# A change to a kernel

A Trainium2 kernel in Tile for eight cores. Each change is traced through the code before it is run; then its result is given, and at the end why.

## The inputs

From the reference program:

~~~python
kernel_name = 'mk_conv_preact_d1_conv_nchw128_1e71f8'
~~~

The reference program's inputs, by name, type and shape, before any split over the cores:

~~~text
x: bfloat16 [1, 128, 224, 224]
L0_conv_b_rel_table: bfloat16 [169, 4]
L0_conv_b_qkv_w: bfloat16 [384, 128]
L0_conv_b_proj_w: bfloat16 [128, 128]
L0_conv_b_proj_b: bfloat16 [128]
L0_conv_b_ln_g: bfloat16 [128]
L0_conv_b_ln_b: bfloat16 [128]
L0_conv_b_fc1_w: bfloat16 [512, 128]
L0_conv_b_fc1_b: bfloat16 [512]
L0_conv_b_fc2_w: bfloat16 [128, 512]
L0_conv_b_fc2_b: bfloat16 [128]
L0_conv_g_rel_table: bfloat16 [3969, 4]
L0_conv_g_qkv_w: bfloat16 [384, 128]
L0_conv_g_proj_w: bfloat16 [128, 128]
L0_conv_g_proj_b: bfloat16 [128]
L0_conv_g_ln_g: bfloat16 [128]
L0_conv_g_ln_b: bfloat16 [128]
L0_conv_g_fc1_w: bfloat16 [512, 128]
L0_conv_g_fc1_b: bfloat16 [512]
L0_conv_g_fc2_w: bfloat16 [128, 512]
L0_conv_g_fc2_b: bfloat16 [128]
~~~

## The kernel

This version passes the check below. Parts that the changes do not touch are left out, as marked.

~~~python
import numpy as np
import concourse.bass as bass
from concourse import mybir
BF = mybir.dt.bfloat16
F32 = mybir.dt.float32
AF = mybir.ActivationFunctionType
OP = mybir.AluOpType
ET = mybir.EngineType
ALL = [list(range(8))]
SQ = float(np.sqrt(32.0))
NF = 6272
SH = 25.0
LIM = 60.0
def input_shard_spec():
    return {}
def kernel(tc, ins, outs):
    nc = tc.nc
    act, vec, pool, pe, sp = nc.scalar, nc.vector, nc.gpsimd, nc.tensor, nc.sync
    pid = nc.partition_id()
    act.preload_act_table_set("natural_log_exp_and_others")
    W = {k[8:]: v for k, v in ins.items() if k != "x"}
    xf = ins["x"][:, :, :, :].rearrange("o c h w -> (o c) (h w)")
    xu = xf.rearrange("p (c u) -> p c u", u=392)
    of = outs[0][:, :, :, :].rearrange("o c h w -> (o c) (h w)")
# ... lines 25 to 39 left out
    cdat = np.concatenate([eye, eye - 1.0 / 128, np.tile(np.eye(32)[::-1], (4, 1)), np.ones((128, 32)),
# ... lines 41 to 43 left out
    Ts = nc.dram_tensor("Ts", [4 * 63 * 63], BF)
    G2 = [nc.dram_tensor(f"G2_{a}", [8, 128, 980], BF) for a in range(3)]
    KV = [nc.dram_tensor(f"KV_{a}", [8, 128, 3328], BF) for a in range(3)]
    open_pools = []
    def enter(cm):
        open_pools.append(cm)
        return cm.__enter__()
    cst = enter(tc.tile_pool(name="cst", bufs=1))
    S_pool = enter(tc.tile_pool(name="S", bufs=2, space=bass.MemoryType.PSUM))
    A_pool = enter(tc.tile_pool(name="A", bufs=2, space=bass.MemoryType.PSUM))
    M_pool = enter(tc.tile_pool(name="M", bufs=2, space=bass.MemoryType.PSUM))
    def mt():
        return M_pool.tile([128, 512], F32, name="mt")
    def at():
        return A_pool.tile([128, 512], F32, name="at")
    def st():
        return S_pool.tile([128, 2, 512], F32, name="st")
    cb = cst.tile([128, 1042], BF, name="cb")
    gr = cst.tile([128, 128], F32, name="gr")
# ... lines 63 to 67 left out
    ytp = enter(tc.tile_pool(name="ytp", bufs=1))
    wplc = tc.tile_pool(name="wpl", bufs=1)
# ... lines 70 to 72 left out
    eps5 = cst.tile([128, 1], F32, name="eps5")
    vec.memset(eps5[:], 1e-5)
    def load_w(pf, wp, q):
        wn = wp.tile([128, 3, 128], BF, name="wn" + pf)
        q.dma_start(out=wn[:], in_=W[pf + "_qkv_w"][:, :].rearrange("(j o) i -> o j i", j=3))
        pw = wp.tile([128, 128], BF, name="pw" + pf)
        q.dma_start(out=pw[:], in_=W[pf + "_proj_w"][:, :])
        f1 = wp.tile([128, 4, 128], BF, name="f1" + pf)
        q.dma_start(out=f1[:], in_=W[pf + "_fc1_w"][:, :].rearrange("(j e) i -> e j i", j=4))
        f2 = wp.tile([128, 512], BF, name="f2" + pf)
        q.dma_start(out=f2[:], in_=W[pf + "_fc2_w"][:, :])
        v = wp.tile([128, 4], BF, name="v" + pf)
        for i, n in enumerate(["_proj_b", "_ln_g", "_ln_b", "_fc2_b"]):
            q.dma_start(out=v[:, i:i + 1], in_=W[pf + n][:].rearrange("(p o) -> p o", o=1))
        b1 = wp.tile([128, 4], BF, name="b1" + pf)
        q.dma_start(out=b1[:], in_=W[pf + "_fc1_b"][:].rearrange("(j p) -> p j", j=4))
        return wn, pw, f1, f2, v, b1
    def prep(r, pf, wp, wn, pw, f1, f2, v, b1):
        ps = mt()
# ... lines 92 to 94 left out
        w4 = cst.tile([128, 4, 128], BF, name="w4" + pf)
# ... lines 96 to 98 left out
        ps = mt()
        for j in range(4):
            pe.matmul(ps[:, j * 128:(j + 1) * 128], f2[:, j * 128:(j + 1) * 128], ident, start=True, stop=True)
        w2t = wp.tile([128, 4, 128], BF, name="w2t" + pf)
        vec.tensor_copy(w2t[:], ps[:].rearrange("p (j f) -> p j f", j=4))
        yield
        ps = mt()
# ... lines 106 to 109 left out
        cbv = cst.tile([128, 1], F32, name="cbv" + pf)
        vec.tensor_copy(cbv[:], ps[:, 128:129])
        r["cb"] = cbv
        nhl = wp.tile([128, 2, 128], BF, name="nhl" + pf)
        mhl = cst.tile([128, 2, 128], BF, name="mhl" + pf)
        tf = wp.tile([128, 2, 128], F32, name="tf" + pf)
        vec.tensor_copy(tf[:, 0, :], ps[:, 0:128])
        gf = wp.tile([128, 4], F32, name="gf" + pf)
        vec.tensor_copy(gf[:], v[:])
        vec.tensor_scalar(out=tf[:, 1, :], in0=tf[:, 0, :], scalar1=gf[:, 1:2], scalar2=None, op0=OP.mult)
# ... lines 120 to 124 left out
        bc = wp.tile([128, 6, 128], BF, name="bc" + pf)
        on = wp.tile([128, 128], BF, name="on" + pf)
        vec.memset(on[:], 1.0)
        b1f = wp.tile([128, 4], F32, name="b1f" + pf)
# ... lines 129 to 137 left out
        cr = cst.tile([128, 128], F32, name="cr" + pf)
# ... lines 139 to 141 left out
    gs = cst.tile([128, 6], F32, name="gs")
# ... lines 143 to 146 left out
    one32 = cst.tile([128, 1], F32, name="one32")
    tiny = cst.tile([128, 1], F32, name="tiny")
    flg = cst.tile([128, 48], F32, name="flg")
    nbm = cst.tile([128, 1], F32, name="nbm")
    bex = cst.tile([128, 2], F32, name="bex")
    EB = [cst.tile([128, 4, 44, 32], BF, name="E1"), cst.tile([128, 4, 32, 32], BF, name="E2")]
    tn = wpl.tile([63, 63, 4], BF, name="tn")
    tt = wpl.tile([63, 4, 63], BF, name="tt")
    def load_weights():
        raww["b"] = load_w("b", wpl, act)
        act.dma_start(out=tn[:], in_=W["g_rel_table"][:, :].rearrange("(u v) h -> u v h", u=63))
        pool.tensor_copy(tt[:], tn[:].rearrange("u v h -> u h v"))
        raww["g"] = load_w("g", wpl, sp)
        sp.dma_start(out=Ts[:].rearrange("(h u v) -> u h v", h=4, u=63), in_=tt[:])
    def setup_b():
        vec.tensor_copy(one32[:], cb[:, 785:786])
        vec.memset(tiny[:], 1e-37)
        vec.memset(flg[:], 0.0)
        for _ in prep(wb, "b", wpl, *raww["b"]):
            pass
    def setup_g():
        yield from prep(wg, "g", wpl, *raww["g"])
        for nm in "qk":
            t = cst.tile([128, 2, 128], BF, name="wa" + nm)
# ... lines 171 to 176 left out
        bm = wpl.tile([63, 2], F32, name="bm")
        vec.tensor_reduce(out=bm[:, 0:1], in_=tt[:].rearrange("u h v -> u (h v)"), op=OP.max, axis=mybir.AxisListType.X)
        vec.tensor_reduce(out=bm[:, 1:2], in_=tt[:].rearrange("u h v -> u (h v)"), op=OP.min, axis=mybir.AxisListType.X)
        bmb = wpl.tile([63, 2, 128], BF, name="bmb")
# ... lines 181 to 186 left out
        vec.tensor_scalar(out=nbm[:], in0=bex[:, 0:1], scalar1=-1.0, scalar2=None, op0=OP.mult)
        yield
    def etab_load(s1r):
        raws = []
        for h in range(4):
            raw = s1r.tile([128, 60, 32], BF, name="ebraw", bufs=4)
            for r2 in range(4):
                sp.dma_start(out=raw[32 * r2:32 * r2 + 32, :, :], in_=bass.AP(Ts[:].tensor, h * 3969 + (3 - r2) * 63, [[1, 32], [63, 60], [1, 32]]))
            raws.append(raw)
        return raws
    def etab(s1r, h, raw):
        e = s1r.tile([128, 1920], BF, name="ebf", bufs=2)
        for c0 in range(0, 1920, 960):
            ps = st()
            for i in range(2):
                pe.matmul(ps[:, i, :480], flp4, raw[:].rearrange("p u j -> p (u j)")[:, c0 + 480 * i:c0 + 480 * i + 480], start=True, stop=True)
            act.activation(e[:, c0:c0 + 960].rearrange("p (i f) -> p i f", i=2), ps[:, :, :480], AF.Exp, bias=nbm[:])
            yield
        for j, (o, n) in enumerate(((half * 512, 1408), (pid * 128, 1024))):
            vec.tensor_copy(EB[j][:, h, :, :].rearrange("p u j -> p (u j)"), e[:, bass.ds(o, n)])
    def stage1(exact):
        y1c = tc.tile_pool(name="y1p", bufs=1)
        y1p = y1c.__enter__()
        Y1 = y1p.tile([128, 128, 49], BF, name="Y1")
        s1c = tc.tile_pool(name="s1", bufs=1)
        s1 = s1c.__enter__()
        s1rc = tc.tile_pool(name="s1r", bufs=3)
        s1r = s1rc.__enter__()
        xo = s1.tile([128, NF], BF, name="xo")
# ... lines 216 to 218 left out
        braw = s1.tile([128, 49, 4], BF, name="braw")
# ... lines 220 to 224 left out
        bt = s1.tile([128, 676], BF, name="bt")
        sp.dma_start(out=bt[:], in_=bass.AP(tb, 0, [[0, 128], [1, 676]]))
        if not exact:
            load_weights()
            stt = s1.tile([128, 16, vec.BN_STATS_DIM], F32, name="stt")
            for i in range(16):
                vec.bn_stats(stt[:, i, :], xo[:, i * 392:(i + 1) * 392])
            mv = s1.tile([128, 2], F32, name="mv")
            vec.bn_aggr(mv[:], stt[:])
            mine = s1.tile([128, 2], F32, name="mine")
            vec.tensor_copy(mine[:, 0:1], mv[:, 0:1])
            vec.scalar_tensor_tensor(out=mine[:, 1:2], in0=mv[:, 0:1], scalar=mv[:, 0:1], in1=mv[:, 1:2], op0=OP.mult, op1=OP.add)
            every = s1.tile([128, 8, 2], F32, name="every")
# ... lines 238 to 250 left out
        xn = s1.tile([128, NF + 512], BF, name="xn")
# ... lines 252 to 259 left out
        qT = s1.tile([128, NF + 512], BF, name="qT")
        pool.memset(qT[:, NF:], 0.0)
        kT = s1.tile([128, NF + 512], BF, name="kT")
        pool.memset(kT[:, NF:], 0.0)
        V1 = s1.tile([128, 64, 128], BF, name="V1")
        O1 = s1.tile([128, NF], BF, name="O1")
        chunks = [(i * 512, min(512, NF - i * 512)) for i in range(13)]
        def qk(c):
            c0, n = chunks[c]
            ps = mt()
            pe.matmul(ps[:, :n], wb["q"], xn[:, c0:c0 + n], start=True, stop=True)
            vec.tensor_scalar(out=qT[:, c0:c0 + n], in0=ps[:, :n], scalar1=SQ, scalar2=None, op0=OP.mult)
            ps = mt()
            pe.matmul(ps[:, :n], wb["k"], xn[:, c0:c0 + n], start=True, stop=True)
            act.copy(kT[:, c0:c0 + n], ps[:, :n])
            yield
# ... lines 276 to 290 left out
        def tail(c):
# ... lines 292 to 297 left out
            yc = s1r.tile([128, 512], BF, name="yc")
            act.activation(yc[:, :n], ps[:, :n], AF.Identity, bias=wb["cb"][:])
            sq = s1r.tile([128, 512], BF, name="sq")
# ... lines 301 to 306 left out
            rs = s1r.tile([128, 8], F32, name="rs")
# ... lines 308 to 317 left out
        Yt = ytp.tile([128, 20, 8, 49], BF, name="Yt")
        UA = 36
        NA, NB = 160 * UA, 160 * (49 - UA)
# ... lines 321 to 324 left out
        def send_a():
            for s in range(8):
                eng = (vec.tensor_copy, pool.tensor_copy)[s in (1, 4, 7)]
                eng(ysA[:, s], Y1[:, 18 * (s // 2):18 * (s // 2) + 20, 0:UA])
            with tc.collective(replica_groups=ALL, shared_outs=[yrA], sems=1) as cc:
                (s0,) = cc.sems
                cc.remote_dma_broadcast_einops(yrA, ysA.rearrange("p s c u -> p s (c u)"), remote_sem=s0, rearrange="R p S f -> S p R f")
                cc.wait_inc(s0, 16, acquire=[yrA])
# ... lines 333 to 349 left out
        if exact:
            B1 = s1.tile([128, 4, 8, 49], BF, name="B1")
            B1t = s1.tile([128, 4, 8, 49], BF, name="B1t")
# ... lines 353 to 359 left out
            for p in range(4):
                for hr in range(2):
                    av = [at(), at()]
                    sm = [mt(), mt()]
                    dm = []
                    for hp in range(2):
                        S = st()
# ... lines 367 to 375 left out
                        mx = s1r.tile([128, 16], BF, name="mx1")
                        vec.tensor_reduce(out=mx[:].rearrange("p (a i) -> p a i", a=2), in_=S[:, :, 0:392].rearrange("p a (i t) -> p a i t", t=49), op=OP.max, axis=mybir.AxisListType.X)
                        d = s1r.tile([128, 16, 49], BF, name="dm1")
                        vec.tensor_tensor(out=d[:], in0=mx[:].unsqueeze(2).to_broadcast([128, 16, 49]), in1=dl49.unsqueeze(1).to_broadcast([128, 16, 49]), op=OP.mult)
                        dm.append(d)
                    for hp in range(2):
                        S = st()
# ... lines 383 to 393 left out
                        P = s1r.tile([128, 2, 392], BF, name="P1")
                        act.activation(P[:], S[:, :, 0:392], AF.Exp)
                        for i in range(8):
                            for w in range(2):
                                for hh in range(2):
                                    h = 2 * hp + hh
                                    pe.matmul(av[w][32 * h:32 * h + 32, i * 49:(i + 1) * 49], V1[64 * w:64 * w + 49, p * 16 + hr * 8 + i, 32 * h:32 * h + 32],
                                              P[64 * w:64 * w + 49, hh, i * 49:(i + 1) * 49], start=True, stop=True, tile_position=(64 * w, 32 * h))
                        for w in range(2):
                            for hh in range(2):
                                h = 2 * hp + hh
                                pe.matmul(sm[w][32 * h:32 * h + 32, 0:392], ones[64 * w:64 * w + 49, :], P[64 * w:64 * w + 49, hh, :], start=True, stop=True,
                                          tile_position=(64 * w, 32 * h))
                    for w in range(2):
                        lr = s1r.tile([128, 392], F32, name="lr")
                        act.activation(lr[:], sm[w][:, 0:392], AF.Ln)
                        rr = s1r.tile([128, 392], F32, name="rr")
                        act.activation(rr[:], lr[:], AF.Exp, scale=-1.0)
                        dst = O1[:, p * 1568:(p + 1) * 1568].rearrange("c (t q) -> c t q", q=32)[:, :, 16 * hr + w:16 * hr + 16:2].rearrange("c t i -> c i t")
                        vec.tensor_tensor(out=dst, in0=av[w][:, 0:392].rearrange("c (i t) -> c i t", i=8),
                                          in1=rr[:].rearrange("c (i t) -> c i t", i=8), op=OP.mult)
            for c in range(13):
                for _ in tail(c):
                    pass
        else:
            bx = s1.tile([128, 2], F32, name="bx")
            vec.tensor_reduce(out=bx[:, 0:1], in_=bt[:], op=OP.max, axis=mybir.AxisListType.X)
            vec.tensor_reduce(out=bx[:, 1:2], in_=bt[:], op=OP.min, axis=mybir.AxisListType.X)
            vec.tensor_sub(flg[:, 32:33], bx[:, 0:1], bx[:, 1:2])
            nb1 = s1.tile([128, 1], F32, name="nb1")
            vec.tensor_scalar(out=nb1[:], in0=bx[:, 0:1], scalar1=-1.0, scalar2=None, op0=OP.mult)
            ps = mt()
            for w in range(2):
                pe.matmul(ps[64 * w:64 * w + 64, 0:196], flp[:, 0:64], braw[:].rearrange("p q h -> p (q h)"), start=True, stop=True, tile_position=(0, 64 * w))
            Eb = s1.tile([128, 4, 8, 49], BF, name="Eb")
            es = s1.tile([128, 196], BF, name="es")
# ... lines 430 to 432 left out
            acc = s1.tile([128, 392], F32, name="acc")
            pool.memset(acc[:], 0.0)
            Pst = {}
            def sc(n):
                p, hr, hp = n // 4, n // 2 % 2, n % 2
                S = st()
                for i in range(8):
                    if i == 4:
                        slot(n, 3)
                    for w in range(2):
                        b0 = p * 1568 + 16 * hr + 2 * i + w
# ... lines 444 to 447 left out
                P = s1r.tile([128, 2, 392], BF, name="P1", bufs=5)
# ... lines 449 to 451 left out
            def avn(n):
                p, q4 = n // 4, n % 4
                Ps = [Pst[n // 2 * 2], Pst[n // 2 * 2 + 1]]
                X = [at(), at()]
# ... lines 456 to 465 left out
                lr = s1r.tile([128, 2, 196], F32, name="lr", bufs=4)
                for w in range(2):
                    act.activation(lr[:, w, :], X[w][:, 196:392], AF.Ln, bias=tiny[:])
                rr = s1r.tile([128, 2, 196], BF, name="rr")
                act.activation(rr[:], lr[:], AF.Exp, scale=-1.0)
                for w in range(2):
                    dst = O1[:, p * 1568:(p + 1) * 1568].rearrange("c (t q) -> c t q", q=32)[:, :, 8 * q4 + w:8 * q4 + 8:2].rearrange("c t i -> c i t")
                    vec.tensor_tensor(out=dst, in0=X[w][:, 0:196].rearrange("c (i t) -> c i t", i=4),
                                      in1=rr[:, w, :].rearrange("c (i t) -> c i t", i=4), op=OP.mult)
                lf = lr[:].rearrange("p w q -> p (w q)")
                t = s1r.tile([128, 392], F32, name="lr4", bufs=2)
                pool.tensor_mul(t[:], lf, lf)
                pool.tensor_mul(t[:], t[:], t[:])
                pool.tensor_tensor(out=acc[:], in0=acc[:], in1=t[:], op=OP.add)
            jobs = []
            for c in range(4, 13):
                g0 = ((0, 1, 2, 3, 4, 5, 7, 8, 10)[c - 4])
                jobs.append([g0, (4 if c < 8 else 8 if c < 11 else 12) if g0 % 4 == 3 else g0 + 1, 1, qk(c)])
            for g in range(16):
                jobs.append([max(g - 1, 0), g + 1, 1, vg(g)])
            for c in range(13):
                b = min(c // 3, 3)
                jobs.append([4 * b + 6, 4 * b + 10, 4, tail(c)])
            jobs.append([1, 10, 7, setup_g()])
            for j in jobs:
                j.append(0.0)
            def slot(g, left):
                for j in sorted((j for j in jobs if j[0] <= g), key=lambda j: j[1]):
                    j[4] += j[2] / max((j[1] - g - 1) * 3 + left, 1)
                    while j[4] > 0.999 and j[2] > 0:
                        j[4] -= 1
                        j[2] -= 1
                        next(j[3], None)
                    if j[2] == 0:
                        for _ in j[3]:
                            pass
                        jobs.remove(j)
            with tc.manual_schedule(engines={ET.PE, ET.Activation, ET.DVE, ET.SP}):
                for c in range(4):
                    for _ in qk(c):
                        pass
                for n in range(16):
                    if n == 5:
                        raws.extend(etab_load(s1r))
                    sc(n)
                    slot(n, 2)
                    if n > 1:
                        avn(n - 2)
                    slot(n, 1)
                avn(14)
                slot(16, 1)
                avn(15)
                live = [j[3] for j in sorted(jobs, key=lambda j: j[1])]
                run, sent = [], False
                def etabs():
                    for h in range(4):
                        yield from etab(s1r, h, raws[h])
                et = etabs()
                while live or run:
                    if sent:
                        next(et, 0)
                    if not sent and len(live) + len(run) <= 4:
                        send_a()
                        sent = True
                    if live and len(run) < 3 and (sent or len(live) > 4):
                        run.append(live.pop(0))
                    run = [j for j in reversed(run) if next(j, 0) is None][::-1]
                vec.tensor_reduce(out=flg[:, 33:34], in_=acc[:], op=OP.max, axis=mybir.AxisListType.X)
                vec.tensor_scalar(out=flg[:, 33:34], in0=flg[:, 33:34], scalar1=LIM ** -3, scalar2=None, op0=OP.mult)
        if exact:
            send_a()
        send_b(() if exact else et)
        s1rc.__exit__(None, None, None)
        s1c.__exit__(None, None, None)
        y1c.__exit__(None, None, None)
        return Yt
    def stage2(exact, Yt0):
        pools2 = []
        def enter2(cm):
            pools2.append(cm)
            return cm.__enter__()
        kvp = enter2(tc.tile_pool(name="kvp", bufs=4))
        pp = enter2(tc.tile_pool(name="pp", bufs=7))
        p2 = enter2(tc.tile_pool(name="p2", bufs=1))
        kv1 = enter2(tc.tile_pool(name="kv1", bufs=2))
        rp = enter2(tc.tile_pool(name="rp", bufs=2))
        if exact:
            Wk = p2.tile([128, 47, 32], BF, name="Wk")
            Wk2 = p2.tile([128, 35, 32], BF, name="Wk2")
            Wq = p2.tile([128, 47, 32], BF, name="Wq")
            Wq2 = p2.tile([128, 35, 32], BF, name="Wq2")
            Wf = rp.tile([128, 63 * 32], BF, name="Wf", bufs=1)
# ... lines 558 to 561 left out
            Wg = rp.tile([128, 63 * 32], BF, name="Wg", bufs=1)
# ... lines 563 to 566 left out
        Yq1 = p2.tile([128, 3584], BF, name="Yq1")
        cxs = [p2.tile([128, 4, 2, 128], BF, name=f"cx{i}") for i in range(2)]
        if exact:
            for t in cxs:
                vec.memset(t[:], 0.0)
        Y0 = p2.tile([128, 7, 1024], BF, name="Y0")
# ... lines 573 to 578 left out
        vec.tensor_copy(yq1v[:, :, :, 0], yqv[:, :, :, 0])
        for b in range(1 if exact else 2, 7):
            for r in range(2):
                pool.tensor_copy(y0v[:, 16 * r:16 * r + 16, b], y0s[r][:, :, b])
        xr1 = zo1 = p2.tile([128, 128, 28], BF, name="zo1")
        O2 = p2.tile([128, 3584], BF, name="O2")
        rcv = Y0[:].rearrange("p b n -> p (b n)").rearrange("p (r f) -> p r f", r=8)
        DEL = (56, 168, 672)
# ... lines 587 to 591 left out
        def g_k(src, kt):
            for t in range(2):
                for hp in range(2):
                    ps = mt()
                    pe.matmul(ps[:], wa["k"][:, hp, :], src[:, 512 * t:512 * t + 512], start=True, stop=True)
                    if hp:
                        act.activation(kt[:, hp, t * 512:(t + 1) * 512], ps[:], AF.Identity, bias=one32[:])
                    else:
                        vec.tensor_scalar(out=kt[:, hp, t * 512:(t + 1) * 512], in0=ps[:], scalar1=one32[:], scalar2=None, op0=OP.add)
                yield
        def g_v(src, vt):
            for t in range(2):
                ps = mt()
                for j in range(4):
                    kb = 4 * t + j
                    pe.matmul(ps[:, j * 128:(j + 1) * 128], src[:, 128 * kb:128 * kb + 128], wg["v"], start=True, stop=True)
                dst, sr = vt[:, t * 4:t * 4 + 4, :], ps[:].rearrange("p (j f) -> p j f", j=4)
                if t:
                    vec.tensor_copy(dst, sr)
                else:
                    act.copy(dst, sr)
            yield
        def g_sq(kt):
            sq = rp.tile([128, 2, 1024], BF, name="ksq")
            vec.tensor_mul(sq[:], kt, kt)
            return sq
        def g_rep(kt, sq, rep):
            nb = rp.tile([128, 2, 1024], BF, name="knb")
            for t in range(2):
                for hp in range(2):
                    ps = mt()
                    pe.matmul(ps[:], blk64, sq[:, hp, t * 512:(t + 1) * 512], start=True, stop=True)
                    if hp:
                        act.copy(nb[:, hp, t * 512:(t + 1) * 512], ps[:])
                    else:
                        vec.tensor_copy(nb[:, hp, t * 512:(t + 1) * 512], ps[:])
                yield
            m = rp.tile([128, 2, 512], mybir.dt.uint16, name="kmask")
            r1 = sq[:, :, 0:512]
            vec.tensor_tensor(out=m[:], in0=nb[:, :, 0:512], in1=nb[:, :, 512:1024], op=OP.is_gt)
            vec.tensor_copy(r1, kt[:, :, 512:1024])
            yield
            vec.copy_predicated(r1, m[:], kt[:, :, 0:512])
            yield
            vec.tensor_tensor(out=nb[:, :, 0:512], in0=nb[:, :, 0:512], in1=nb[:, :, 512:1024], op=OP.max)
            yield
            src = r1
            for n, dst in ((256, sq[:, :, 512:768]), (128, rep)):
                vec.tensor_tensor(out=m[:, :, 0:n], in0=nb[:, :, 0:n], in1=nb[:, :, n:2 * n], op=OP.is_gt)
                vec.tensor_copy(dst, src[:, :, n:2 * n])
                if n > 128:
                    yield
                vec.copy_predicated(dst, m[:, :, 0:n], src[:, :, 0:n])
                yield
                if n > 128:
                    vec.tensor_tensor(out=nb[:, :, 0:n], in0=nb[:, :, 0:n], in1=nb[:, :, n:2 * n], op=OP.max)
                src = dst
            for _ in range(3):
                yield
        def g_shift(kt, rep, qa, n, qt, proj, wq):
            nb = n // 128
            cx = cxs[cxi[0] % 2]
            cxi[0] += 1
            for qb in range(0, nb, 1 if exact else 2):
                if exact:
                    mx = rp.tile([128, 4, 2], F32, name="mx2")
                    for h in range(4):
                        hp, hh = h // 2, h % 2
                        for t in range(2):
                            ps = mt()
                            for r1 in range(4):
                                o = (15 - 4 * qb - r1 + 16 * t if n == 512 else 3 - r1 + 16 * t) * 32
                                pe.matmul(ps[32 * r1:32 * r1 + 32, :], ident[32 * h:32 * h + 32, 32 * h:32 * h + 32], wq[32 * h:32 * h + 32, o:o + 512],
                                          start=True, stop=False, tile_position=(32 * h, 32 * r1))
                            pe.matmul(ps[:], qa[64 * hh:64 * hh + 64, hp, qb * 128:(qb + 1) * 128], kt[64 * hh:64 * hh + 64, hp, t * 512:(t + 1) * 512],
                                      start=False, stop=True, tile_position=(64 * hh, 0))
                            vec.tensor_reduce(out=mx[:, h, t:t + 1], in_=ps[:], op=OP.max, axis=mybir.AxisListType.X)
                    vec.tensor_tensor(out=mx[:, :, 0], in0=mx[:, :, 0], in1=mx[:, :, 1], op=OP.max)
                    vec.tensor_copy(cx[:, qb, :, 32:65:32], mx[:, :, 0].rearrange("p (a b) -> p a b", a=2))
                else:
                    nq = min(2, nb - qb)
                    pss = [mt(), mt()]
                    for i in range(nq):
                        for hp in range(2):
                            for hh in range(2):
                                o = (2 * i + hp) * 128
                                pe.matmul(pss[hh][:, o:o + 128], qa[64 * hh:64 * hh + 64, hp, (qb + i) * 128:(qb + i + 1) * 128],
                                          rep[64 * hh:64 * hh + 64, hp, :], start=True, stop=True, tile_position=(64 * hh, 0))
                    for hh in range(2):
                        vec.tensor_reduce(out=cx[:, qb:qb + nq, :, 32 + 32 * hh], in_=pss[hh][:, 0:256 * nq].rearrange("p (i a k) -> p i a k", a=2, k=128),
                                          op=OP.max, axis=mybir.AxisListType.X)
                yield
            if n == 512:
                yield
            for hp in range(2):
                if hp and n == 512:
                    yield
                ps = mt()
                for qb in range(nb):
                    pe.matmul(ps[:, qb * 128:(qb + 1) * 128], wa["q"][:, hp, :], proj(qb), start=True, stop=False)
                    pe.matmul(ps[:, qb * 128:(qb + 1) * 128], cx[:, qb, hp, :], nident, start=False, stop=True)
                act.copy(qt[:, hp, 0:n], ps[:, 0:n])
            yield
        def prep1(b):
            kt = kv1.tile([128, 2, 1024], BF, name="kt1")
            vt = kv1.tile([128, 8, 128], BF, name="vt1", bufs=3)
            qa = kv1.tile([128, 2, 512], BF, name="qa1")
            qt = kv1.tile([128, 2, 512], BF, name="qt1")
            yq = Yq1[:].rearrange("p (r j b) -> p r j b", r=16, j=32)[:, :, :, b]
            rep = kv1.tile([128, 2, 128], BF, name="rep1")
            yield from g_k(Y0[:, b, :], kt)
            if not exact:
                sq = g_sq(kt[:])
            for hp in range(2):
                ps = mt()
                pe.matmul(ps[:], wa["q"][:, hp, :], yq, start=True, stop=True)
                act.copy(qa[:, hp, :], ps[:])
            yield
            yield from g_v(Y0[:, b, :], vt)
            units1[b] = (kt, vt, qt)
            if not exact:
                yield from g_rep(kt[:], sq, rep[:])
                pass
            yield from g_shift(kt, rep, qa, 512, qt, lambda qb: yq[:, 4 * qb:4 * qb + 4, :], Wq[:].rearrange("p u j -> p (u j)") if exact else None)
        def prep1_first():
            kt = kv1.tile([128, 2, 1024], BF, name="kt1")
            vt = kv1.tile([128, 8, 128], BF, name="vt1", bufs=3)
            qa = kv1.tile([128, 2, 512], BF, name="qa1")
            qt = kv1.tile([128, 2, 512], BF, name="qt1")
            yq = yq1v[:, :, :, 0]
            rep = kv1.tile([128, 2, 128], BF, name="rep1")
            sq = rp.tile([128, 2, 1024], BF, name="ksq")
            nb = rp.tile([128, 2, 1024], BF, name="knb")
            m = rp.tile([128, 2, 512], mybir.dt.uint16, name="kmask")
            for t in range(2):
                S = st()
# ... lines 728 to 735 left out
            for t in range(2):
                for hp in range(2):
                    ps = mt() if t else at()
                    pe.matmul(ps[:], blk64, sq[:, hp, 512 * t:512 * t + 512], start=True, stop=True)
                    if t and not hp:
                        vec.tensor_copy(nb[:, hp, 512 * t:512 * t + 512], ps[:])
                    else:
                        act.copy(nb[:, hp, 512 * t:512 * t + 512], ps[:])
            S = st()
            for hp in range(2):
                pe.matmul(S[:, hp, :], wa["q"][:, hp, :], yq, start=True, stop=True)
            act.copy(qa[:], S[:])
            S = st()
            for kb in range(8):
# ... lines 750 to 752 left out
            src = kt[:]
            for n, dst in ((512, sq[:, :, 0:512]), (256, sq[:, :, 512:768]), (128, rep[:])):
                vec.tensor_tensor(out=m[:, :, 0:n], in0=nb[:, :, 0:n], in1=nb[:, :, n:2 * n], op=OP.is_gt)
                vec.tensor_copy(dst, src[:, :, n:2 * n])
                vec.copy_predicated(dst, m[:, :, 0:n], src[:, :, 0:n])
                if n > 128:
                    vec.tensor_tensor(out=nb[:, :, 0:n], in0=nb[:, :, 0:n], in1=nb[:, :, n:2 * n], op=OP.max)
                src = dst
            for r in range(2):
                act.copy(y0v[:, 16 * r:16 * r + 16, 1], y0s[r][:, :, 1])
            act.copy(yq1v[:, :, :, 1:7], yqv[:, :, :, 1:7])
            yield from g_shift(kt, rep, qa, 512, qt, lambda qb: yq[:, 4 * qb:4 * qb + 4, :], None)
        def rowload(a):
            yt = ytp.tile([128, 20, 8, 49], BF, name="Yt")
            for r in range(8):
                sp.dma_start(out=yt[:, :, r, :], in_=G2[a][r, :, :].rearrange("p (c u) -> p c u", u=49))
            xr = rp.tile([128, 128, 7], BF, name="xr2", bufs=3)
            sp.dma_start(out=xr[:], in_=xu[:, :, bass.ds(pid * 7 + (224 + 56 * a), 7)])
            rows2[a] = dict(yt=yt, xr=xr)
            yield
        def rowkv(a):
            yf = rows2[a]["yt"][:].rearrange("p c r u -> p (c r u)")
            xr = rows2[a]["xr"]
            yw = rp.tile([128, 1024], BF, name="yw2", bufs=1)
            yq = rp.tile([128, 896], BF, name="yq2", bufs=3)
            pool.tensor_copy(yw[:, 0:992].rearrange("p (r j) -> p r j", r=31),
                             yf[:, bass.ds(bk * 32 + DEL[a], 6944)].rearrange("p (r j) -> p r j", r=31)[:, :, 0:32])
            pool.tensor_copy(yw[:, 992:1024], yf[:, bass.ds(bk * 32 + (DEL[a] + 6944), 32)])
            pool.tensor_copy(yq[:].rearrange("p (r j b) -> p r j b", r=4, j=32),
                             yf[:, bass.ds(pid * 896 + DEL[a], 896)].rearrange("p (r b j) -> p r j b", r=4, b=7))
            yield
            if a < 2:
                yield from rowload(a + 1)
            kv = kvp.tile([128, 3328], BF, name="kv2")
            yield from g_k(yw[:], kv[:, 0:2048].rearrange("p (a n) -> p a n", a=2))
            yield from g_v(yw[:], kv[:, 2048:3072].rearrange("p (k f) -> p k f", k=8))
            rep = kv[:, 3072:3328].rearrange("p (a n) -> p a n", a=2)
            if exact:
                vec.memset(rep, 0.0)
            else:
                sq = g_sq(kv[:, 0:2048].rearrange("p (a n) -> p a n", a=2))
                yield from g_rep(kv[:, 0:2048].rearrange("p (a n) -> p a n", a=2), sq, rep)
            with tc.collective(replica_groups=ALL, shared_outs=[KV[a][:, :, :]], sems=1) as cc:
                (s0,) = cc.sems
                cc.remote_dma_broadcast_einops(KV[a][:, :, :], kv[:], remote_sem=s0, repeat="R p f -> S R p f")
                cc.wait_inc(s0, 16, acquire=[KV[a][:, :, :]])
            rows2[a]['yq'] = yq
            yield
        kvs = {}
        def load2(m):
            kvs[m] = kvp.tile([128, 3328], BF, name="kv2")
            pool.dma_start(out=kvs[m][:], in_=KV[m // 7][m % 7 + 1, :, :])
            yield
        def prep2(m):
            a, b = m // 7, m % 7
            kv = kvs.pop(m)
            kt = kv[:, 0:2048].rearrange("p (a n) -> p a n", a=2)
            vt = kv[:, 2048:3072].rearrange("p (k f) -> p k f", k=8)
            qa = kvp.tile([128, 2, 128], BF, name="qa2", bufs=2)
            qt = kvp.tile([128, 2, 128], BF, name="qt2")
            yq = rows2[a]["yq"][:].rearrange("p (r j b) -> p r j b", r=4, j=32)[:, :, :, b]
            ps = mt()
            for hp in range(2):
                pe.matmul(ps[:, hp * 128:(hp + 1) * 128], wa["q"][:, hp, :], yq, start=True, stop=True)
            act.copy(qa[:], ps[:, 0:256].rearrange("p (a n) -> p a n", a=2))
            wins2[m] = (kt, vt, qt)
            yield
            yield from g_shift(kt, kv[:, 3072:3328].rearrange("p (a n) -> p a n", a=2), qa, 128, qt, lambda qb: yq,
                               Wq2[:].rearrange("p u j -> p (u j)") if exact else None)
        def g_tail(Osl, rsl, n, emit):
            nj = n // 128
            ps = mt()
            pe.matmul(ps[:, :n], wg["p"], Osl, start=True, stop=False)
            pe.matmul(ps[:, :n], cmat, rsl, start=False, stop=True)
            yc = rp.tile([128, 512], BF, name="yc")
            act.activation(yc[:, :n], ps[:, :n], AF.Identity, bias=wg["cb"][:])
            sq = rp.tile([128, 512], BF, name="sq")
            vec.tensor_mul(sq[:, :n], yc[:, :n], yc[:, :n])
            yield
            yield
            pv = mt()
            for j in range(nj):
                pe.matmul(pv[:, j:j + 1], sq[:, j * 128:(j + 1) * 128], inv, start=True, stop=True)
            rs = rp.tile([128, 8], F32, name="rs")
            act.activation(rs[:, 0:nj], pv[:, 0:nj], AF.Ln, bias=eps5[:])
            act.activation(rs[:, 4:4 + nj], rs[:, 0:nj], AF.Exp, scale=-0.5)
            pz = mt()
            for j in range(nj):
                for t in range(2):
                    pe.matmul(pz[:, j * 128:(j + 1) * 128], yc[:, j * 128:(j + 1) * 128], wg["m"][:, t, :], start=(t == 0), stop=(t == 1))
            for j in range(nj):
                emit(j, pz[:, j * 128:(j + 1) * 128], rs[:, 4 + j:5 + j])
            yield
        def xrload():
            sp.dma_start(out=xr1[:], in_=xu[:, :, bass.ds(pid * 28, 28)])
            yield
        def addc():
            for c in range(0, 128, 16):
                vec.tensor_tensor(out=xr1[:, c:c + 16], in0=xr1[:, c:c + 16], in1=wg["c"][:, c:c + 16].unsqueeze(2).to_broadcast([128, 16, 28]), op=OP.add)
                yield
        def addc2():
            for a in range(3):
                xr = rows2[a]["xr"]
                vec.tensor_tensor(out=xr[:], in0=xr[:], in1=wg["c"][:].unsqueeze(2).to_broadcast([128, 128, 7]), op=OP.add)
                yield
        def tail1():
            for c in range(7):
                def emit(j, pz, rs, c=c):
                    u = c * 4 + j
                    vec.scalar_tensor_tensor(out=zo1[:, :, u], in0=pz, scalar=rs, in1=xr1[:, :, u], op0=OP.mult, op1=OP.add)
                yield from g_tail(O2[:, c * 512:(c + 1) * 512], Yq1[:, c * 512:(c + 1) * 512], 512, emit)
        def tail2(a):
            d = rows2[a]
            zo = d["zo"] = rp.tile([128, 128, 7], BF, name="zo2")
            gens = []
            for c0, n in ((0, 512), (512, 384)):
                def emit(j, pz, rs, c0=c0):
                    u = c0 // 128 + j
                    vec.scalar_tensor_tensor(out=zo[:, :, u], in0=pz, scalar=rs, in1=d["xr"][:, :, u], op0=OP.mult, op1=OP.add)
                gens.append(g_tail(d["O"][:, c0:c0 + n], d["yq"][:, c0:c0 + n], n, emit))
            while gens:
                for t in list(gens):
                    if next(t, 0) is not None:
                        gens.remove(t)
                    yield
        lands = [rcv, None]
        def osend(i):
            if i == 1:
                yl = ytp.tile([128, 20, 8, 49], BF, name="Yt")
                lands[1] = yl[:].rearrange("p c r u -> p (c r u)")[:, 0:7168].rearrange("p (r f) -> p r f", r=8)
            src = zo1[:, 32 * i:32 * i + 32, :] if i < 4 else rows2[i - 4]["zo"][:]
            land = lands[i % 2]
            with tc.collective(replica_groups=ALL, shared_outs=[land], sems=1) as cc:
                (s0,) = cc.sems
                cc.remote_dma_broadcast_einops(land, src.rearrange("p c u -> p (c u)"), remote_sem=s0, repeat="R p f -> S p R f")
                cc.wait_inc(s0, 16, acquire=[land])
            yield
        def ocopy(i):
            land = lands[i % 2]
            u, nc_ = (28, 8) if i < 4 else (7, 32)
            for q in range(4):
                asm = rp.tile([128, 1792], BF, name="asm1", bufs=3)
                eng = act.copy if i == 6 and q % 2 else vec.tensor_copy
                eng(asm[:].rearrange("p (c r u) -> p c r u", r=8, u=u), land[:, :, 224 * q:224 * q + 224].rearrange("p r (c u) -> p c r u", u=u))
                c0, u0 = (32 * i + 8 * q, 0) if i < 4 else (32 * q, 224 + 56 * (i - 4))
                sp.dma_start(out=ou[:, c0:c0 + nc_, u0:u0 + 8 * u], in_=asm[:].rearrange("p (c u) -> p c u", u=8 * u))
                yield
# ... lines 900 to 902 left out
        def emit_S(g, hp):
            ph, b, k = groups[g]
            S = st()
            kt, vt, qt = wins2[b] if ph else units1[b]
            kbs = [4 * k + 3 - j for j in range(4)] if ph else [k]
            if exact:
                wt = (Wk2 if ph else Wk)[:].rearrange("p u j -> p (u j)")
                for r2 in range(4):
                    for hh in range(2):
                        h = 2 * hp + hh
                        o = (31 - 4 * kbs[0] - r2) * 32
                        pe.matmul(S[32 * r2:32 * r2 + 32, hh, :], i4[32 * h:32 * h + 32, :], wt[32 * h:32 * h + 32, o:o + 512], start=True, stop=False,
                                  tile_position=(32 * h, 32 * r2))
            n = 512 // len(kbs)
            for j, kb in enumerate(kbs):
                for hh in range(2):
                    pe.matmul(S[:, hh, j * n:(j + 1) * n], kt[64 * hh:64 * hh + 64, hp, kb * 128:(kb + 1) * 128], qt[64 * hh:64 * hh + 64, hp, :],
                              start=not exact, stop=(not exact) or j == len(kbs) - 1, tile_position=(64 * hh, 0))
            P = pp.tile([128, 2, 512], BF, name="P2")
            act.activation(P[:], S[:], AF.Exp, bias=0.0 if exact else -SH)
            if not exact:
                o = (28 - 4 * kbs[0]) * 32
                (pool if hp and not ph else vec).tensor_tensor(out=P[:], in0=P[:], in1=EB[ph][:, 2 * hp:2 * hp + 2, :, :].rearrange("p h u j -> p h (u j)")[:, :, o:o + 512], op=OP.mult)
            state[g, hp] = P
        def emit_AV(g):
            ph, b, k = groups[g]
            Ps = [state.pop((g, 0)), state.pop((g, 1))]
            if ph == 0:
                if k == 0:
                    state["av"] = (at(), at())
                av, sm = state["av"]
                vt = units1[b][1]
                for dst, isum in ((av, 0), (sm, 1)):
                    for h in range(4):
                        pe.matmul(dst[32 * h:32 * h + 32, :], ones if isum else vt[:, k, 32 * h:32 * h + 32], Ps[h // 2][:, h % 2, :],
                                  start=(k == 0), stop=(k == 7), tile_position=(0, 32 * h))
                if k == 7:
                    lr = rp.tile([128, 512], F32, name="lr", bufs=1)
                    act.activation(lr[:], sm[:], AF.Ln, bias=tiny[:])
                    if not exact:
                        vec.tensor_reduce(out=flg[:, b:b + 1], in_=lr[:], op=OP.max, axis=mybir.AxisListType.X, apply_absolute_value=True)
                    rr = rp.tile([128, 512], BF, name="rr")
                    act.activation(rr[:], lr[:], AF.Exp, scale=-1.0)
                    vec.tensor_tensor(out=O2[:].rearrange("p (r j b) -> p r j b", r=16, j=32)[:, :, :, b],
                                      in0=av[:].rearrange("p (r j) -> p r j", r=16), in1=rr[:].rearrange("p (r j) -> p r j", r=16), op=OP.mult)
            else:
                d = rows2[b // 7]
                if b % 7 == 0 and k == 0:
                    d["O"] = rp.tile([128, 896], BF, name="O3")
                if k == 0:
                    state["av"] = at()
                av = state["av"]
                vt = wins2[b][1]
                for j in range(4):
                    kb = 4 * k + 3 - j
                    for isum in range(2):
                        for h in range(4):
                            pe.matmul(av[32 * h:32 * h + 32, isum * 128:isum * 128 + 128], ones if isum else vt[:, kb, 32 * h:32 * h + 32],
                                      Ps[h // 2][:, h % 2, j * 128:(j + 1) * 128], start=(k == 0 and j == 0 and isum == 0), stop=(k == 1 and j == 3 and isum == 1),
                                      tile_position=(0, 32 * h))
                if k == 1:
                    lr = rp.tile([128, 512], F32, name="lr", bufs=1)
                    act.activation(lr[:, 0:128], av[:, 128:256], AF.Ln, bias=tiny[:])
                    if not exact:
                        vec.tensor_reduce(out=flg[:, 7 + b:8 + b], in_=lr[:, 0:128], op=OP.max, axis=mybir.AxisListType.X, apply_absolute_value=True)
                    rr = rp.tile([128, 512], BF, name="rr")
                    act.activation(rr[:, 0:128], lr[:, 0:128], AF.Exp, scale=-1.0)
                    vec.tensor_tensor(out=d["O"][:].rearrange("p (r j b) -> p r j b", r=4, j=32)[:, :, :, b % 7],
                                      in0=av[:, 0:128].rearrange("p (r j) -> p r j", r=4), in1=rr[:, 0:128].rearrange("p (r j) -> p r j", r=4), op=OP.mult)
        jobs = []
        for b in range(1, 7):
            jobs.append([8 * (b - 1), 8 * b, 11 if exact else 21, prep1(b)])
        for a in range(3):
            jobs.append([(10, 19, 28)[a], (26, 35, 44)[a], 6 if exact else 16, rowkv(a)])
        jobs.append([2, 3, 1, rowload(0)])
        for m in range(21):
            jobs.append([52 + 2 * m if m > 3 else 44 + m, 53 + 2 * m if m > 3 else 48 + m, 1, load2(m)])
            jobs.append([54 + 2 * m, 56 + 2 * m, 3, prep2(m)])
        jobs.append([36, 37, 1, xrload()])
        jobs.append([50, 59, 8, addc()])
        jobs.append([62, 72, 3, addc2()])
        jobs.append([59, 65, 22, tail1()])
        for a in range(2):
            jobs.append([72 + 14 * a, 78 + 14 * a, 10, tail2(a)])
        for i, g in enumerate((66, 70, 75, 80, 85, 92)):
            jobs.append([g, g + 1, 1, osend(i)])
            jobs.append([g + 2, g + 6, 4, ocopy(i)])
        for j in jobs:
            j.append(0.0)
        def slot(g, left):
            for j in sorted((j for j in jobs if j[0] <= g), key=lambda j: j[1]):
                j[4] += j[2] / max((j[1] - g - 1) * 3 + left, 1)
                while j[4] > 0.999 and j[2] > 0:
                    j[4] -= 1
                    j[2] -= 1
                    next(j[3], None)
                if j[2] == 0:
                    for _ in j[3]:
                        pass
                    jobs.remove(j)
        NG = len(groups)
        with tc.manual_schedule(engines={ET.PE, ET.Activation, ET.DVE, ET.SP}):
            wps = at()
            def warm(n):
                for _ in range(n):
                    pe.matmul(wps[:], ident, cb[:, 0:512], start=True, stop=True)
            if exact:
                act.copy(yq1v[:, :, :, 1:7], yqv[:, :, :, 1:7])
            for _ in prep1(0) if exact else prep1_first():
                pass
            for g in range(NG):
                emit_S(g, 0)
                slot(g, 3)
                emit_S(g, 1)
                slot(g, 2)
                if g > 1:
                    emit_AV(g - 2)
                slot(g, 1)
            emit_AV(NG - 2)
            emit_AV(NG - 1)
            for j in jobs:
                for _ in j[3]:
                    pass
            if not exact:
                vec.tensor_reduce(out=fm[:, 0:1], in_=flg[:], op=OP.max, axis=mybir.AxisListType.X)
                with tc.collective(replica_groups=ALL, shared_outs=[fa[:]], sems=1) as cc:
                    (s0,) = cc.sems
                    cc.remote_dma_broadcast_einops(fa[:], fm[:], remote_sem=s0, repeat="R p f -> S p R f")
                    cc.wait_inc(s0, 16, acquire=[fa[:]])
            for f in (tail2(2), osend(6), ocopy(6)):
                for _ in f:
                    pass
        for cm in reversed(pools2):
            cm.__exit__(None, None, None)
    fm = cst.tile([128, 4], F32, name="fm")
    vec.memset(fm[:], 0.0)
    fa = cst.tile([128, 8, 4], F32, name="fa")
    fr = cst.tile([128, 128], BF, name="fr")
    f1 = cst.tile([128, 2], F32, name="f1")
    fi = cst.tile([1, 1], mybir.dt.int32, name="fi")
    y = stage1(False)
    wplc.__exit__(None, None, None)
    stage2(False, y)
    vec.tensor_reduce(out=f1[:, 0:1], in_=fa[:], op=OP.max, axis=mybir.AxisListType.XY)
    vec.tensor_scalar(out=f1[:, 1:2], in0=f1[:, 0:1], scalar1=LIM, scalar2=None, op0=OP.is_le)
    vec.tensor_scalar(out=fr[:], in0=ones[:, 0:1].to_broadcast([128, 128]), scalar1=f1[:, 1:2], scalar2=None, op0=OP.mult)
    ps = mt()
    pe.matmul(ps[:, 0:1], fr[:], ones[:, 0:1], start=True, stop=True)
    vec.tensor_scalar(out=fi[:], in0=ps[0:1, 0:1], scalar1=-1.0, scalar2=128.0, op0=OP.mult, op1=OP.add)
# ... lines 1052 to 1057 left out
~~~

## The check

Each version is built for the chip and then run in the instruction-level simulator with its race detector on. The run must end, and the outputs must be finite and agree with the reference within bounds. A version can fail by a data race, a semaphore race, a deadlock, NaN or inf, wrong values, a read of memory that it has not written, or a refusal by the build. The simulator fills memory that was never written with NaN and refuses most reads of bytes that still belong to an earlier tile. Tile gives a tile its slot at its first write; tiles of one tag take their slots in the order in which the code first writes them, while other ready work may be reordered; a deadlock over slots is found when the kernel is built. The race detector takes semaphore waits and drains, with what follows from them, as order. Queue order serves between TensorE's matmuls and transposes, except in the row-tile case below; on another engine it does not order a compute instruction's write after an earlier compute instruction's read, whatever the distance. It also counts as data races, when nothing orders them, two engines on one PSUM bank and 32-partition quadrant, reads included; two matmuls from different row tiles of one tiling mode into one bank and quadrant; and two Pool instructions in which different Q7 cores both read or both write the same 16 partitions, the cores being counted from each operand's start partition. A wait on an engine's compute instruction covers its earlier compute instructions. Most reads of SBUF or PSUM bytes last written under another tensor's name are refused, padding included.

## Change 1, to the kernel above

~~~diff
--- before.py
+++ after.py
@@ -598,7 +598,7 @@
                         act.activation(kt[:, hp, t * 512:(t + 1) * 512], ps[:], AF.Identity, bias=one32[:])
                     else:
                         vec.tensor_scalar(out=kt[:, hp, t * 512:(t + 1) * 512], in0=ps[:], scalar1=one32[:], scalar2=None, op0=OP.add)
-                yield
+                    yield
         def g_v(src, vt):
             for t in range(2):
                 ps = mt()
@@ -610,7 +610,7 @@
                     vec.tensor_copy(dst, sr)
                 else:
                     act.copy(dst, sr)
-            yield
+                yield
         def g_sq(kt):
             sq = rp.tile([128, 2, 1024], BF, name="ksq")
             vec.tensor_mul(sq[:], kt, kt)
@@ -625,7 +625,7 @@
                         act.copy(nb[:, hp, t * 512:(t + 1) * 512], ps[:])
                     else:
                         vec.tensor_copy(nb[:, hp, t * 512:(t + 1) * 512], ps[:])
-                yield
+                    yield
             m = rp.tile([128, 2, 512], mybir.dt.uint16, name="kmask")
             r1 = sq[:, :, 0:512]
             vec.tensor_tensor(out=m[:], in0=nb[:, :, 0:512], in1=nb[:, :, 512:1024], op=OP.is_gt)
@@ -670,16 +670,17 @@
                     vec.tensor_copy(cx[:, qb, :, 32:65:32], mx[:, :, 0].rearrange("p (a b) -> p a b", a=2))
                 else:
                     nq = min(2, nb - qb)
-                    pss = [mt(), mt()]
-                    for i in range(nq):
-                        for hp in range(2):
-                            for hh in range(2):
+                    for hh in range(2):
+                        ps = mt()
+                        for i in range(nq):
+                            for hp in range(2):
                                 o = (2 * i + hp) * 128
-                                pe.matmul(pss[hh][:, o:o + 128], qa[64 * hh:64 * hh + 64, hp, (qb + i) * 128:(qb + i + 1) * 128],
+                                pe.matmul(ps[:, o:o + 128], qa[64 * hh:64 * hh + 64, hp, (qb + i) * 128:(qb + i + 1) * 128],
                                           rep[64 * hh:64 * hh + 64, hp, :], start=True, stop=True, tile_position=(64 * hh, 0))
-                    for hh in range(2):
-                        vec.tensor_reduce(out=cx[:, qb:qb + nq, :, 32 + 32 * hh], in_=pss[hh][:, 0:256 * nq].rearrange("p (i a k) -> p i a k", a=2, k=128),
+                        vec.tensor_reduce(out=cx[:, qb:qb + nq, :, 32 + 32 * hh], in_=ps[:, 0:256 * nq].rearrange("p (i a k) -> p i a k", a=2, k=128),
                                           op=OP.max, axis=mybir.AxisListType.X)
+                        if not hh:
+                            yield
                 yield
             if n == 512:
                 yield
@@ -706,7 +707,7 @@
                 ps = mt()
                 pe.matmul(ps[:], wa["q"][:, hp, :], yq, start=True, stop=True)
                 act.copy(qa[:, hp, :], ps[:])
-            yield
+                yield
             yield from g_v(Y0[:, b, :], vt)
             units1[b] = (kt, vt, qt)
             if not exact:
@@ -836,6 +837,7 @@
             rs = rp.tile([128, 8], F32, name="rs")
             act.activation(rs[:, 0:nj], pv[:, 0:nj], AF.Ln, bias=eps5[:])
             act.activation(rs[:, 4:4 + nj], rs[:, 0:nj], AF.Exp, scale=-0.5)
+            yield
             pz = mt()
             for j in range(nj):
                 for t in range(2):
@@ -932,7 +934,9 @@
                     state["av"] = (at(), at())
                 av, sm = state["av"]
                 vt = units1[b][1]
-                for dst, isum in ((av, 0), (sm, 1)):
+                for dst, isum in ((sm, 1), (av, 0)):
+                    if not isum:
+                        yield
                     for h in range(4):
                         pe.matmul(dst[32 * h:32 * h + 32, :], ones if isum else vt[:, k, 32 * h:32 * h + 32], Ps[h // 2][:, h % 2, :],
                                   start=(k == 0), stop=(k == 7), tile_position=(0, 32 * h))
@@ -954,6 +958,8 @@
                 av = state["av"]
                 vt = wins2[b][1]
                 for j in range(4):
+                    if j == 2:
+                        yield
                     kb = 4 * k + 3 - j
                     for isum in range(2):
                         for h in range(4):
@@ -971,17 +977,17 @@
                                       in0=av[:, 0:128].rearrange("p (r j) -> p r j", r=4), in1=rr[:, 0:128].rearrange("p (r j) -> p r j", r=4), op=OP.mult)
         jobs = []
         for b in range(1, 7):
-            jobs.append([8 * (b - 1), 8 * b, 11 if exact else 21, prep1(b)])
+            jobs.append([8 * (b - 1), 8 * b, 15 if exact else 28, prep1(b)])
         for a in range(3):
-            jobs.append([(10, 19, 28)[a], (26, 35, 44)[a], 6 if exact else 16, rowkv(a)])
+            jobs.append([(10, 19, 28)[a], (26, 35, 44)[a], 9 if exact else 22, rowkv(a)])
         jobs.append([2, 3, 1, rowload(0)])
         for m in range(21):
             jobs.append([52 + 2 * m if m > 3 else 44 + m, 53 + 2 * m if m > 3 else 48 + m, 1, load2(m)])
-            jobs.append([54 + 2 * m, 56 + 2 * m, 3, prep2(m)])
+            jobs.append([54 + 2 * m, 56 + 2 * m, 4, prep2(m)])
         jobs.append([36, 37, 1, xrload()])
         jobs.append([50, 59, 8, addc()])
         jobs.append([62, 72, 3, addc2()])
-        jobs.append([59, 65, 22, tail1()])
+        jobs.append([59, 65, 29, tail1()])
         for a in range(2):
             jobs.append([72 + 14 * a, 78 + 14 * a, 10, tail2(a)])
         for i, g in enumerate((66, 70, 75, 80, 85, 92)):
@@ -991,7 +997,7 @@
             j.append(0.0)
         def slot(g, left):
             for j in sorted((j for j in jobs if j[0] <= g), key=lambda j: j[1]):
-                j[4] += j[2] / max((j[1] - g - 1) * 3 + left, 1)
+                j[4] += j[2] / max((j[1] - g - 1) * 4 + left, 1)
                 while j[4] > 0.999 and j[2] > 0:
                     j[4] -= 1
                     j[2] -= 1
@@ -1012,14 +1018,18 @@
                 pass
             for g in range(NG):
                 emit_S(g, 0)
+                slot(g, 4)
+                emit_S(g, 1)
                 slot(g, 3)
-                emit_S(g, 1)
+                fin = emit_AV(g - 2) if g > 1 else iter(())
+                next(fin, 0)
                 slot(g, 2)
-                if g > 1:
-                    emit_AV(g - 2)
+                for _ in fin:
+                    pass
                 slot(g, 1)
-            emit_AV(NG - 2)
-            emit_AV(NG - 1)
+            for g in (NG - 2, NG - 1):
+                for _ in emit_AV(g):
+                    pass
             for j in jobs:
                 for _ in j[3]:
                     pass
~~~

### Trace

1. The hunks in order.
- g_k, g_rep: `yield` moves into the inner loop; g_v: `yield` moves into the `for t` loop. The tiles are `mt()`, `kt`, `vt`, `nb`.
- g_shift, not exact: `pss=[mt(), mt()]` becomes one `ps` per `hh`, reduced at once, with a yield between.
- prep1: a yield after each `qa` copy.
- g_tail: a yield between the `rs` activations and `pz`.
- emit_AV: becomes a generator. Phase 0 writes `sm` before `av` with a yield between; phase 1 yields at `j == 2`.
- jobs: counts 28/15, 22/9, 4, 29.
- slot: weight `*4` with four calls per group.
- main loop: `slot(g,4..1)`, with AV(g-2) split around `slot(g,2)`, and the last two AVs drained.

2. Is every generator call consumed now? emit_AV is called in two places. In the loop, `next(fin, 0)` is followed by `for _ in fin`; at the end, `for _ in emit_AV(g)`. For g = 0 and 1, `iter(())` is harmless. At g = 2 the first `next` pops both P tiles and writes `sm`; the rest writes `av`. All 32-row blocks are issued, and the k==7 and k==1 endings run in the second part.

3. Do the counts match? prep1: g_k 4, qa 2, g_v 2, g_rep 4+3+3+3 = 13, g_shift 4+1+1+1 = 7, in all 28. Exact: 8+7 = 15. rowkv: 1+1+4+2+13+1 = 22 (21 for a = 2); exact 9. prep2: 1+2+1 = 4. tail1: 7 times 4 = 28 against 29. tail2: each g_tail now yields 4 times and the exhausting pass also yields, so 10. A count too high meets `next(j[3], None)`; a count too low is drained by `for _ in j[3]`.

4. Do the deadlines hold with weight 4? At g = j[1]-1, left = 1 the divisor is 1, so all remaining calls run. prep1(b) therefore ends by g = 8b-1, before emit_S of group 8b, taking phase 0 as 56 groups and phase 1 as 42 (the lines that fill `groups` are left out). prep2(m) ends by g = 55+2m, before group 56+2m.

5. Does the shift of one-call jobs matter? load2(m), m > 3, at g = 52+2m gains 1/4, 1/3, 1/2, so it runs at left = 2, between the halves of AV(50+2m). `kv2` has 4 buffers, so load2(m) takes the slot of window m-4. That window's last AV is of group 49+2m, issued whole at g = 51+2m. No later read in program order needs the slot, so the DMA only waits for finished code.

6. Can the halves of AV lose data to slot jobs? In phase 0 `vt1` has 3 buffers; AV of window b reaches g = 8b+9, where prep1(b+2) is running. Its `vt` replaces that of b-1, last read at g = 8b+1. P: emit_S fills two per group, so groups g-2, g-1, g hold 6 of 7, and AV(g-2) ends before emit_S(g+1). The slot suffices.

7. Does writing `sm` before `av` upset the A slots? Both `at()` calls come at k = 0, but the slot comes at first write: `sm`, then `av`. The older pair is read at k = 7 by `act.activation(lr[:], sm[:], AF.Ln...)` and the `O2` tensor_tensor, both earlier in program order on ACT and DVE. PE waits only for earlier instructions, so no cycle arises. Slot jobs use `mt()`; none printed in the loop calls `at()`.

8. Do accumulation flags survive the split? Phase 0: each `dst[32*h:...]` has its own bank × quadrant group, started at k = 0. Phase 1: start is true only for k = 0, j = 0, isum = 0, per quadrant h; columns 128:256 then find clear bits and overwrite. That is the idiom the Trainium skill's PSUM page gives for two groups sharing a bank. The yield before j = 2 puts foreign matmuls only into other banks, so the bits remain.

9. g_shift row tiles: could two row tiles meet in one bank? In the new loop `ps` for hh = 0 receives only tile_position (0, 0) writes, K = 64, and hh = 1 a fresh `ps` with (64, 0). The reduce reads `ps` before release, so a reused slot's first matmul waits on DVE. For nq = 1, columns 0:256 are written and `256*nq` read; for nq = 2, 0:512 and 512. The `o` formula and the `cx` column 32+32*hh are as they were.

10. Is `cx` clobbered over the added yield? Two `cxs` alternate by `cxi`. prep1 windows follow each other, prep1(6) ends by g = 47, and prep2(0) starts at 54, each ending before the next begins. At most one g_shift is open, so the next takes the other buffer.

11. Are two M buffers enough across yields? In g_k, g_v, g_rep and the qa loop the drain precedes the yield. In g_tail `pv` is read by Ln before the new yield and `pz` comes after. In these generators no `mt` tile is held across a yield.

12. Three live `ksq`/`knb`/`kmask` on 2 buffers would block in-order DVE. rowkv makes `sq` in call 9 and last uses it in call 18 of 22 over 16 groups (for a = 2, calls 8 and 17): rowkv(0) about g = 16 to 23, rowkv(1) from about 25, ending near 32; rowkv(2) from about 33 to 40. prep1 uses call 5 to 18 of 28 over 8 groups: prep1(3) about 17 to 21, prep1(4) 25 to 29, prep1(5) 33 to 37, prep1(6) from 41. Two live at most, and even strict rotation finds each older one released. `yw2` with one buffer: rowkv(0) reads it to about g = 16, rowkv(1) writes after 19.

13. `rs`, `yc`, `sq` in tail2: two g_tails alternate, so A's `rs` and B's `rs` are both live over the new yield, on 2 buffers. tail1 ends by g = 64, tail2(0) starts at 72, so no third exists.

14. Consumers of O: the last `O2` write comes in AV(55) at g = 57, tail1 from 59. AV(69) ends at g = 71, tail2(0) from 72; AV(83) at 85, tail2(1) from 86. `zo1` is complete by 64, osend(0) at 66; osend(5) at 92 follows tail2(1), done by 91. addc ends by 58 and addc2 by 71. All values are defined before use.

15. New operands: none changes engine or memory, and Pool touches no new tile. Collective order stays rowkv(0), (1), (2), then osend.

16. Weighing: every change is a reordering that keeps each tile's writer and reader in program order, with no count of live tiles above its buffers. The riskiest new access is the split AV, with `sm` first on the A slots; it is closed by `for _ in fin` before the next emit_S, and by the k = 7 reads standing earlier. The left-out lines of `groups` leave a small doubt. The forecast is a pass.

Verdict before the run: it passes the check (chance of passing: 86 in 100).

### Result

The version deadlocked.

~~~text
concourse.bass_interp.DeadlockException: Deadlock detected!
Tile yw2_13407 (needed by I-13409, InstTensorCopy from kernel.py::779) is waiting for a slot of tag 'yw2' (without tag= or offset=, a tile's tag is its name) of pool 'rp' (bufs=1); all of that tag's slots are held by yw2_12639.
If the tiles on a line above must be live at the same time, raise bufs= for their tag or give some of them another tag.
Core 0, ins I-13553, InstMatmult from kernel.py::596 deadlocked waiting for instruction I-13409, InstTensorCopy from kernel.py::779 to complete in instruction I-13553
Core 0, ins I-13554, InstTensorScalarPtr from kernel.py::600 deadlocked waiting for instruction I-13553, InstMatmult from kernel.py::596 to complete in instruction I-13554
Core 0, ins I-13555, InstMatmult from kernel.py::941 deadlocked waiting for instruction I-13553, InstMatmult from kernel.py::596 to start in instruction I-13555
Core 0, ins I-13556, InstMatmult from kernel.py::941 deadlocked waiting for instruction I-13555, InstMatmult from kernel.py::941 to start in instruction I-13556
Core 0, ins I-13557, InstMatmult from kernel.py::941 deadlocked waiting for instruction I-13556, InstMatmult from kernel.py::941 to start in instruction I-13557
Core 0, ins I-13560, InstMatmult from kernel.py::692 deadlocked waiting for instruct
~~~

## Trying a fix

The message has `yw2_13407` waiting on the one `yw2` buffer, held by `yw2_12639`; PE stands at I-13553, line 596 in `g_k`. Step 12 cleared `yw2` with the 22-call figures only. With `exact`, the changed count is 9. rowkv(1) copies, loads, then needs four `g_k` and two `g_v` calls, so call 8 is its last read of `yw`. The credits put it at `slot(32, 3)`. rowkv(2) has no `rowload`, so its call 2 already starts `g_k`, at `slot(31, 3)`. PE, in order, waits there for a Pool copy whose slot needs later PE matmuls. The extra yields in `g_k` and `g_v` set this off. The cut ends at line 692. rowkv(2) must begin `g_k` after rowkv(1)'s call 8. A yield for the missing `rowload` supplies that without space. rowkv(1) itself is safe: call 3 at `slot(24, 4)`, rowkv(0)'s call 8 at `slot(23, 3)`.

~~~diff
--- before.py
+++ after.py
@@ -785,4 +785,6 @@
             if a < 2:
                 yield from rowload(a + 1)
+            else:
+                yield
             kv = kvp.tile([128, 3328], BF, name="kv2")
             yield from g_k(yw[:], kv[:, 0:2048].rearrange("p (a n) -> p a n", a=2))
~~~

rowkv(2) now reaches `g_k` in call 3, at `slot(33, 4)`, after rowkv(1)'s last read at `slot(32, 3)`. Its calls become 9 and 22, equal to the counts; the exact path still issues the collective at g = 43, before load2(0). In the other path `ksq`, `knb` and `kmask` keep at most two live. No space is added. A second fault hidden behind the first in the exact path is the remaining risk. Chance of passing: 88 in 100.

The patched version passed the check.

The pass bears out that one `yield` keeping `rowkv(2)` in step with the others clears this deadlock and uncovers no second one; the patched version was not run on a chip. It cures the fault at its source and keeps every line of the change. It gives up some earliness: `rowkv(2)` now enters `g_k` one call later. A second `yw2` buffer is another place to mend, if space allows; that was not tested.

## Why change 1 failed

A `bufs=1` tag whose tiles PE reads is safe under a `tc.manual_schedule` that keeps PE in written order only if PE's last read of the old tile is written before its first read of the new one. That follows from PE's written order and from the new tile's wait for the old tile's release. Before the change, with 6 calls and three slots per group, `rowkv(1)`'s last `g_v` came at g = 31 (left 3) and `rowkv(2)`'s first `g_k` at g = 32 (left 1). The message does not name the path, and the lines that build the `exact` path are left out. With 22 calls, `rowkv(1)` ends its reads of `yw` before g = 28, where `rowkv(2)` may start, so only the `exact` counts give this crossing.

On a chip. The build stops while the instructions are being ordered, so no program exists and nothing reaches a chip.

The trace in hindsight. Step 12 went wrong: "`yw2` with one buffer: rowkv(0) reads it to about g = 16, rowkv(1) writes after 19". It used the count of 22 and left out `exact`, where `9 if exact else 22` spreads the reads across most of the window. It also left out the pair `rowkv(1)` and `rowkv(2)`. Running `slot` for 9 calls from g = 19 and from g = 28 would have shown the crossing.

Step 3 accepted "exact 9" as a matching count. That holds for `a < 2`: `if a < 2` leaves `rowkv(2)` 8 yields. Step 3 had noted "21 for a = 2", but only for the count, not for which call does what. A count equal to the yields says nothing of pace.

Step 16's "no count of live tiles above its buffers" therefore fails for `yw2`.

To carry over. When a change alters the call counts or slot weights of interleaved generators, replay the pacing for each mode, `exact` included, and for each neighbouring pair that shares a one-buffer tag. On an engine kept in written order, the last read of the old tile must be issued before the first read of the new one.
